# A change to a kernel

A Trainium2 kernel in Tile for eight cores. Each change is traced through the code before it is run; then its result is given, and at the end why.

## The inputs

From the reference program:

~~~python
kernel_name = 'mk_macaron_d1_jaxref_r8_a7a9cc'
~~~

The reference program's inputs, by name, type and shape, before any split over the cores:

~~~text
L0_attn_x: bfloat16 [8, 512, 128]
L0_attn_w_qkv: bfloat16 [192, 128]
L0_attn_w_proj: bfloat16 [128, 128]
L0_attn_q_gain: bfloat16 [16]
L0_ffn_router_w: bfloat16 [8, 128]
L0_ffn_rg: bfloat16 [8, 128, 512]
L0_ffn_ru: bfloat16 [8, 128, 512]
L0_ffn_rd: bfloat16 [8, 512, 128]
L0_ffn_sg: bfloat16 [128, 1024]
L0_ffn_su: bfloat16 [128, 1024]
L0_ffn_sd: bfloat16 [1024, 128]
~~~

## The kernel

This version passes the check below. Parts that the changes do not touch are left out, as marked.

~~~python
import contextlib
import itertools
import numpy as np
import ml_dtypes
import concourse.bass as bass
from concourse import mybir
AF = mybir.ActivationFunctionType
ALU = mybir.AluOpType
AX = mybir.AxisListType
BF = mybir.dt.bfloat16
F16 = mybir.dt.float16
F32 = mybir.dt.float32
I32 = mybir.dt.int32
EPS = float(np.finfo(np.float32).eps)
GRP = [list(range(8))]
W = 104
CAP = 640.0
OFF = 1000.0
ASC = 1.0 / 64
GMAX = 21.0
def input_shard_spec():
    return {"L0_attn_x": (("core_a", "core_b", "hbm"), None, None)}
def bc(ap, axis, n):
    u = ap.unsqueeze(axis)
    shape = list(u.shape)
    shape[axis] = n
    return u.to_broadcast(shape)
def kernel(tc, ins, outs):
    nc = tc.nc
    V, A, G, T, S = nc.vector, nc.scalar, nc.gpsimd, nc.tensor, nc.sync
# ... lines 31 to 34 left out
    c16 = np.concatenate([np.eye(128), ut, np.ones((128, 128)), np.tile(np.arange(W)[None] - OFF, (128, 1)), ut - 1.0,
                          np.tile(np.arange(128)[None], (128, 1)), tok, np.tile(128.0 * np.arange(6)[None], (128, 1)),
                          np.tile((np.arange(16) > 0)[None], (128, 1))], 1).astype(np.float16)
# ... lines 38 to 41 left out
    tie = np.tile((-1e-30 * np.arange(8))[None], (128, 1))
# ... lines 43 to 45 left out
    c32 = np.concatenate([np.eye(128), cs, tie, selh, np.tile(640.0 * np.arange(8)[None], (128, 1))], 1).astype(np.float32)
# ... lines 47 to 50 left out
    with tc.sbuf_pool(name="w", bufs=1) as wp, tc.sbuf_pool(name="a", bufs=1) as ap, tc.sbuf_pool(name="s", bufs=2) as sp:
      if True:
        x0 = wp.tile([128, 4, 128], BF, name="x0")
        vpid = V.partition_id()
        dum = wp.tile([128, 1], F32, name="dum")
# ... lines 56 to 59 left out
        k16 = wp.tile([128, NC16], F16, name="k16")
        A.dma_start(out=k16[:, 0:384], in_=c16_d[:, 0:384])
        A.dma_start(out=k16[:, 384:NC16], in_=c16_d[:, 384:NC16])
        rw = wp.tile([8, 128], BF, name="rw")
        S.dma_start(out=rw[:], in_=ins["L0_ffn_router_w"][:, :])
        k32 = wp.tile([128, 212], F32, name="k32")
        A.dma_start(out=k32[:], in_=c32_d[:, :])
        tw = wp.tile([64, 5, 128], BF, name="tw")
        S.dma_start(out=tw[:, 0:3, :], in_=ins["L0_attn_w_qkv"].rearrange("(k p) h -> p k h", p=64))
        S.dma_start(out=tw[:, 3:5, :], in_=ins["L0_attn_w_proj"].rearrange("(k p) h -> p k h", p=64))
        sg = wp.tile([128, 1024], BF, name="sg")
        su = wp.tile([128, 1024], BF, name="su")
        sd = wp.tile([128, 8, 128], BF, name="sd")
# ... lines 73 to 75 left out
        gain_b = wp.tile([128, 16], BF, name="gain_b")
        S.dma_start(out=gain_b[:], in_=ins["L0_attn_q_gain"][:].unsqueeze(0).to_broadcast([128, 16]))
        pid = S.partition_id()
        rmask = wp.tile([128, 16], F32, name="rmask")
        S.dma_start(out=rmask[:], in_=tri_d[bass.ds(pid, 1), :].to_broadcast([128, 16]))
        eg = wp.tile([128, 1, 512], BF, name="eg")
        eu = wp.tile([128, 1, 512], BF, name="eu")
        ed = wp.tile([128, 4, 128], BF, name="ed")
# ... lines 84 to 86 left out
        rg = wp.tile([128, 8, 512], BF, name="rg")
        ru = wp.tile([128, 8, 512], BF, name="ru")
        rd = wp.tile([128, 8, 4, 128], BF, name="rd")
        def load_experts():
            for e in range(8):
                S.dma_start(out=rg[:, e], in_=ins["L0_ffn_rg"][e])
                S.dma_start(out=ru[:, e], in_=ins["L0_ffn_ru"][e])
                S.dma_start(out=rd[:, e], in_=ins["L0_ffn_rd"][e].rearrange("(p c) h -> p c h", c=4))
# ... lines 95 to 99 left out
        thr, rst = k16[:, o + 320:o + 326], k16[:, o + 326:o + 342]
        id16, u16, one16, iot = k16[:, 0:128], k16[:, 128:256], k16[:, 256:384], k16[:, 384:384 + W]
        QX = [ap.tile([128, 4, 128], F16, name="Q%d" % i) for i in range(2)]
        KS = [ap.tile([128, 4, 128], F16, name="K%d" % i) for i in range(2)]
        for t in QX + KS:
            G.memset(t[:], 0.0)
        for s in range(2):
            G.memset(KS[s][:].rearrange("p i (g c) -> p i g c", g=4)[:, :, :, 9 * s + 8:9 * s + 9], 1.0)
        KT = [[ap.tile([128, 512], F16, name="KT%d%d" % (s, g)) for g in range(4)] for s in range(2)]
        for t in KT[0] + KT[1]:
            G.memset(t[:], 0.0)
        va = ap.tile([128, 4, 4, 9], F16, name="va")
        G.memset(va[:], 1.0)
        rwT = wp.tile([128, 8], F32, name="rwT")
        rwb = wp.tile([128, 8], BF, name="rwb")
        rsum = wp.tile([128, 8], F32, name="rsum")
        idb = wp.tile([128, 128], BF, name="idb")
        V.tensor_copy(idb[:], id16)
        oneb = wp.tile([128, 128], BF, name="oneb")
        V.tensor_copy(oneb[:], one16)
        with tc.psum_pool(name="pp0", bufs=1) as pp0:
            pr = pp0.tile([128, 8], BF, name="pr", tag="m")
# ... lines 122 to 124 left out
            ps = pp0.tile([128, 8], F32, name="ps", tag="m2")
            T.matmul(ps[:], lhsT=oneb[:], rhs=rwb[:], start=True, stop=True)
            V.tensor_copy(rsum[:], ps[:])
        def rsqrt(v, n, iters, nm):
            *_, y = rsqrt_steps(v, n, iters, nm)
            return y
        def rsqrt_steps(v, n, iters, nm):
            y = sp.tile([128, n], F32, name="ry" + nm, tag="ry%d" % n)
            t = sp.tile([128, n], F32, name="rt" + nm, tag="rt%d" % n)
            u = sp.tile([128, n], F32, name="ru" + nm, tag="ru%d" % n)
            V.tensor_scalar(t[:].bitcast(I32), v.bitcast(I32), 1, None, ALU.logical_shift_right)
            yield
            V.tensor_scalar(y[:].bitcast(I32), t[:].bitcast(I32), -1.0, float(0x5F3759DF), ALU.mult, ALU.add)
            V.tensor_scalar(u[:], v, -0.5, None, ALU.mult)
            yield
            for _ in range(iters):
# ... lines 141 to 147 left out
        epsb = wp.tile([128, 2], F32, name="epsb")
        G.memset(epsb[:, 0:1], EPS)
        G.memset(epsb[:, 1:2], 1e-5)
        def rsqrt_act(out, v, scale, col):
            A.activation(out, v, AF.Ln, scale=scale, bias=epsb[:, col:col + 1])
            A.activation(out, out, AF.Exp, scale=-0.5)
        mhalf = wp.tile([128, 4], F32, name="mhalf")
        G.memset(mhalf[:], -0.5)
        iot8 = wp.tile([128, W, 8], F16, name="iot8")
        G.tensor_copy(iot8[:], bc(iot, 2, 8))
        x1 = ap.tile([128, 4, 128], F32, name="x1")
        x2 = ap.tile([128, 4, 128], F32, name="x2")
        wTs = []
        QT = [ap.tile([128, 512], F16, name="QT%d" % X) for X in range(2)]
        gains = ap.tile([128, 16], F32, name="gains")
        gmi = ap.tile([128, 1], I32, name="gmi")
        def gain_steps():
            gm = ap.tile([128, 1], F32, name="gm")
            V.tensor_scalar(gains[:], gain_b[:], float(1.0 / np.sqrt(np.float32(8))), None, ALU.mult)
            V.tensor_reduce(gm[:], gain_b[:], axis=AX.X, op=ALU.max, apply_absolute_value=True)
            V.tensor_scalar(gm[:], gm[:], GMAX, None, ALU.is_gt)
            V.tensor_copy(gmi[:], gm[:])
        def query_transposes(a, pt):
            pq = pt([128, 2, 256], F16, "pqt")
            for X in range(2):
                for b in range(2):
                    T.transpose(pq[:, X, 128 * b:128 * b + 128], QX[X][:, 2 * a + b, :], id16)
            for X in range(2):
                (V.tensor_copy if a else A.copy)(QT[X][:, 256 * a:256 * a + 256], pq[:, X, :])
        def true_max(a, pt):
            for X in range(2):
                for g in range(4):
                    for s in range(2):
                        for i in (2 * a, 2 * a + 1):
                            n = 128 * i + 128
                            pf = pt([128, 512], F32, "pfb")
                            T.matmul(pf[:, 0:n], lhsT=QT[X][:, 128 * i:n], rhs=KT[s][g][:, 0:n], start=True, stop=True)
                            fb = sp.tile([128, 512], F32, name="fb", tag="fb")
                            V.tensor_copy(fb[:, 0:n], pf[:, 0:n])
                            G.affine_select(fb[:, n - 128:n], fb[:, n - 128:n], [[-1, 128]], ALU.is_ge, -1e30, base=0, channel_multiplier=1)
                            V.tensor_reduce(QX[X][:, i, 32 * g + 9 * s + 8:32 * g + 9 * s + 9], fb[:, 0:n], axis=AX.X, op=ALU.max, negate=True)
            query_transposes(a, pt)
        def prep(a, x, pt):
            r = slice(2 * a, 2 * a + 2)
            copy = A.copy
            def small(n, shape, dt=F32):
                return ap.tile(shape, dt, name="%s_%d" % (n, a))
            st, mv, rs = small("pst", [128, 2, 6]), small("pmv", [128, 2, 2]), small("prs", [128, 2])
            for b in range(2):
                V.bn_stats(st[:, b, :], x[:, 2 * a + b, :])
            for b in range(2):
                V.bn_aggr(mv[:, b, :], st[:, b, :])
            rsqrt_act(rs[:], mv[:, :, 1], 1.0, 1)
            yield
            h16 = small("ph16", [128, 2, 128], F16)
            if a:
                nb = small("pnb", [128, 2])
                G.tensor_tensor(nb[:], mv[:, :, 0], rs[:], ALU.mult)
                G.tensor_scalar(nb[:], nb[:], -1.0, None, ALU.mult)
                for b in range(2):
                    A.activation(h16[:, b, :], x[:, 2 * a + b, :], AF.Identity, bias=nb[:, b:b + 1], scale=rs[:, b:b + 1])
                yield
            ph = pt([128, 256], F16, "pha")
            for b in range(2):
                if a == 0:
                    V.tensor_scalar(h16[:, b, :], x[:, 2 * a + b, :], mv[:, b, 0:1], rs[:, b:b + 1], ALU.subtract, ALU.mult)
                T.transpose(ph[:, 128 * b:128 * b + 128], h16[:, b, :], id16)
            if a == 0:
                yield
            hT = small("phT", [128, 256], F16)
            copy(hT[:].rearrange("p (q b) -> p b q", b=2), ph[:].rearrange("p (b q) -> p b q", b=2))
            yield
            pq = pt([128, 2, 256], F32, "pqkv")
            for b in range(2):
                T.matmul(pq[:, b, 0:192], lhsT=hT[:, 128 * b:128 * b + 128], rhs=wTs[0][:, 0:192], start=True, stop=True)
            sq = small("psq", [128, 2, 160])
            A.activation(sq[:], pq[:, :, 0:160], AF.Square)
            kk = small("pkk", [128, 2, 4, 8])
            if a == 0:
                yield
            V.tensor_copy(kk[:], pq[:, :, 128:160].rearrange("p i (h d) -> p i h d", d=8))
            V.tensor_copy(va[:, r, :, 0:8], pq[:, :, 160:192].rearrange("p i (g d) -> p i g d", d=8))
            qv = pq[:, :, 0:128].rearrange("p i (h d) -> p i h d", d=8)
            if a:
                yield
            cs = cst[:, r]
            t1, t2 = small("pt1", [128, 2, 16, 8]), small("pt2", [128, 2, 16, 8])
            k1, k2 = small("pk1", [128, 2, 4, 8]), small("pk2", [128, 2, 4, 8])
            ss, rr_ = small("pss", [128, 40]), small("prr", [128, 40])
            V.tensor_tensor(t1[:], qv, bc(cs[:, :, 0:8], 2, 16), ALU.mult)
            V.tensor_reduce(ss[:], sq[:].rearrange("p i (h d) -> p (i h) d", d=8), axis=AX.X, op=ALU.add)
            rsqrt_act(rr_[:], ss[:], 1.0 / 8, 0)
            V.tensor_tensor(t2[:, :, :, 0:4], qv[:, :, :, 4:8], bc(cs[:, :, 8:12], 2, 16), ALU.mult)
            V.tensor_tensor(t2[:, :, :, 4:8], qv[:, :, :, 0:4], bc(cs[:, :, 12:16], 2, 16), ALU.mult)
            eng = G
            eng.tensor_tensor(k1[:], kk[:], bc(cs[:, :, 0:8], 2, 4), ALU.mult)
            eng.tensor_tensor(k2[:, :, :, 0:4], kk[:, :, :, 4:8], bc(cs[:, :, 8:12], 2, 4), ALU.mult)
            eng.tensor_tensor(k2[:, :, :, 4:8], kk[:, :, :, 0:4], bc(cs[:, :, 12:16], 2, 4), ALU.mult)
            eng.tensor_tensor(k1[:], k1[:], k2[:], ALU.add)
            yield
            rr = rr_[:].rearrange("p (i h) -> p i h", i=2)
            for s in range(2):
                dst = KS[s][:, r].rearrange("p i (g c) -> p i g c", g=4)[:, :, :, 9 * s:9 * s + 8]
                V.tensor_tensor(dst, k1[:], bc(rr[:, :, 16:20], 3, 8), ALU.mult)
            V.tensor_tensor(t1[:], t1[:], t2[:], ALU.add)
            V.tensor_tensor(rr[:, :, 0:16], rr[:, :, 0:16], bc(gains[:], 1, 2), ALU.mult)
            def assemble_q():
                for X in range(2):
                    for s in range(2):
                        dst = QX[X][:, r].rearrange("p i (g c) -> p i g c", g=4)[:, :, :, 9 * s:9 * s + 8]
                        rxs = rr[:, :, 0:16].rearrange("p i (g X s) -> p i g X s", X=2, s=2)[:, :, :, X, s]
                        src = t1[:].rearrange("p i (g X s) d -> p i g X s d", X=2, s=2)[:, :, :, X, s, :]
                        V.tensor_tensor(dst, src, bc(rxs, 3, 8), ALU.mult)
            if a:
                assemble_q()
                yield
            pk = pt([128, 2, 256], F16, "pkt")
            for s in range(2):
                for b in range(2):
                    T.transpose(pk[:, s, 128 * b:128 * b + 128], KS[s][:, 2 * a + b, :], id16)
            if a == 0:
                assemble_q()
            for g in range(4):
                for s in range(2):
                    (V.tensor_copy if a or g > 1 else A.copy)(KT[s][g][32 * g:32 * g + 32, 256 * a:256 * a + 256], pk[32 * g:32 * g + 32, s, :])
                if a and g == 1:
                    yield
                    query_transposes(a, pt)
            if a == 0:
                query_transposes(a, pt)
            yield
        i128r = wp.tile([128, 128, 8], F16, name="i128r")
        msk = wp.tile([128, 2, 128], BF, name="msk")
        w3 = tw[:].rearrange("p k (g c) -> p (k g) c", c=64)
        tab = ap.tile([64, 10, 64], F32, name="t_ab")
        tsc = ap.tile([64, 10], BF, name="t_sc")
        thp = ap.tile([64, 10], F32, name="t_thp")
        thn = ap.tile([64, 10], F32, name="t_thn")
        q1 = ap.tile([64, 10, 64], BF, name="t_q1")
        q2 = ap.tile([64, 10, 64], BF, name="t_q2")
        def tern_a():
            A.activation(tab[:], w3, AF.Abs)
        tsm = ap.tile([64, 10], F32, name="t_sm")
        def tern_b():
            V.tensor_reduce(tsm[:], tab[:], axis=AX.X, op=ALU.add)
        def tern_b2():
            V.tensor_scalar(tsc[:], tsm[:], 1.0 / 64, None, ALU.mult)
            V.tensor_scalar(tsc[:], tsc[:], float(np.float32(ml_dtypes.bfloat16(1e-8))), None, ALU.max)
            V.tensor_scalar(thp[:], tsc[:], 0.501953125, None, ALU.mult)
            V.tensor_scalar(thn[:], tsc[:], -0.501953125, None, ALU.mult)
        def tern_c(k):
            if k == 0:
                V.tensor_tensor(q1[:], w3, bc(thp[:], 2, 64), ALU.is_gt)
            else:
                V.tensor_tensor(q2[:], w3, bc(thn[:], 2, 64), ALU.is_lt)
        def tern_d():
            G.tensor_tensor(q1[:], q1[:], q2[:], ALU.subtract)
            G.tensor_tensor(q1[:], q1[:], bc(tsc[:], 2, 64), ALU.mult)
            G.tensor_tensor(q1[:], q1[:], w3, ALU.subtract)
            G.tensor_tensor(q1[:], q1[:], w3, ALU.add)
        def tern_e(pm):
            pt = pm.tile([128, 320], BF, name="t_pt", tag="m")
            q1v = q1[:].rearrange("p (k g) c -> p k (g c)", g=2)
            for k in range(5):
                T.transpose(pt[:, 64 * k:64 * k + 64], q1v[:, k, :], idb[0:64, 0:64])
            wT = wp.tile([128, 320], BF, name="wT")
            A.copy(wT[:], pt[:])
            return wT
        hd = nc.dram_tensor("hd", [8, 128, 1024], F16)
        ed_d = nc.dram_tensor("ed_d", [8, 5, 128, 128], F32)
        def gather(out, table, idx):
            G.indirect_dma_start(out=out, out_offset=None, in_=table, in_offset=bass.IndirectOffsetOnAxis(ap=idx, axis=0))
        preps = []
        alloc = {}
        def pt_(shape, dt, n):
            return alloc["pt"](shape, dt, n)
        def ffn_ep(x, y):
            with tc.psum_pool(name="epm", bufs=3) as pm, tc.psum_pool(name="epacc", bufs=1) as pacc, \
                    tc.psum_pool(name="epg", bufs=2) as pg, tc.psum_pool(name="epu", bufs=2) as pu:
                ET = mybir.EngineType
                alloc["pt"] = lambda shape, dt, n: pm.tile(shape, dt, name=n, tag="m")
                with tc.manual_schedule(engines={ET.PE, ET.Activation, ET.DVE, ET.Pool, ET.SP}):
                    ffn_ep_body(x, y, pg, pu, pacc, pm)
                big = nc.values_load(gmi[0:1, 0:1], min_val=0, max_val=1)
                with tc.If(big > 0):
                    true_max(0, pt_)
        def ffn_ep_body(x, y, pg, pu, pacc, pm):
            nm = "E"
            def small(n, shape, dt=F32):
                return sp.tile(shape, dt, name=n + nm, tag=n + nm, bufs=1)
            xT = sp.tile([128, 512], BF, name="xT" + nm, tag="xT", bufs=1)
            pt = pm.tile([128, 512], BF, name="pt" + nm, tag="m")
            for j in range(4):
                T.transpose(pt[:, 128 * j:128 * j + 128], x[:, j, :], idb[:])
            A.copy(xT[:], pt[:])
            tern_a()
            pl = pm.tile([128, 4, 8], F32, name="pl" + nm, tag="m")
            for j in range(4):
                T.matmul(pl[:, j, :], lhsT=xT[:, 128 * j:128 * j + 128], rhs=rwb[:], start=True, stop=True)
            st = small("st", [128, 4, 6])
            mv = small("mv", [128, 4, 2])
            for j in range(4):
                V.bn_stats(st[:, j, :], x[:, j, :])
            for j in range(4):
                V.bn_aggr(mv[:, j, :], st[:, j, :])
            vv = small("vv", [128, 8])
            V.tensor_scalar(vv[:, 0:4], mv[:, :, 1], 1e-5, None, ALU.add)
            V.tensor_scalar(vv[:, 4:8], mv[:, :, 1], 1.0 + EPS, EPS * 1e-5, ALU.mult, ALU.add)
            ms = small("ms", [128, 4, 8])
            V.tensor_tensor(ms[:], bc(mv[:, :, 0], 2, 8), bc(rsum[:], 1, 4), ALU.mult)
            steps = rsqrt_steps(vv[:], 8, 3, nm)
            next(steps)
            V.tensor_tensor(ms[:], bc(tieb, 1, 4), ms[:], ALU.subtract)
            next(steps)
            L = small("L", [128, 4, 8])
# ... lines 363 to 377 left out
            V.tensor_tensor(mk[:], L[:], bc(m2[:], 2, 8), ALU.is_ge)
            *_, rs = steps
            mall = small("mall", [128, 8, 32], F16)
            hx = small("hx", [128, 4, 2, 128], F16)
            with tc.collective(replica_groups=GRP, shared_outs=[mall[:], hd[:, :, :]], sems=2) as cc:
# ... lines 383 to 385 left out
                for j in range(4):
                    V.tensor_scalar(h32[:, j, :], x[:, j, :], mv[:, j, 0:1], rs[:, j:j + 1], ALU.subtract, ALU.mult)
                A.copy(hx[:, :, 0, :], h32[:])
                tern_b()
                V.tensor_tensor(hx[:, :, 1, :], h32[:], hx[:, :, 0, :], ALU.subtract)
                cc.wait_inc(rm, inc, acquire=[mall[:]])
                inc2 = cc.remote_dma_broadcast_einops(hd[:, :, :], hx[:].rearrange("p j k c -> p (j k c)"), remote_sem=rh, repeat="R p f -> S R p f")
# ... lines 393 to 395 left out
            for k in range(2):
                ph = pm.tile([128, 512], F16, name="ph%d" % k + nm, tag="m")
                for j in range(4):
                    T.transpose(ph[:, 128 * j:128 * j + 128], hx[:, j, k, :], id16)
                hTk = sp.tile([128, 512], F16, name="hT%d" % k + nm, tag="hT%d" % k, bufs=1)
                A.copy(hTk[:], ph[:])
                hT.append(hTk)
            def gate_up(i, gT, N, wg, wu, cw):
                pgt = pg.tile([128, 512], F32, name="g" + i + nm, tag="g")
                put = pu.tile([128, 512], F32, name="u" + i + nm, tag="u")
                for dst, w in ((pgt, wg), (put, wu)):
                    for c in range(cw):
                        for k in range(2):
                            T.matmul(dst[:, N * c:N * c + N], lhsT=w(c), rhs=gT[k], start=(k == 0), stop=(k == 1))
                return pgt, put
            def product(i, gu, act, eng):
                sl = sp.tile([128, 512], F32, name="sl" + i + nm, tag="sl")
                A.activation(sl[:], gu[0][:], AF.Silu)
                a32 = sp.tile([128, 512], F32, name="a32" + i + nm, tag="a32", bufs=6)
                V.tensor_tensor(a32[:], gu[1][:], sl[:], ALU.mult)
                def split():
                    A.copy(act[0], a32[:])
                    eng.tensor_tensor(act[1], a32[:], act[0], ALU.subtract)
                return split
            sgv, suv = (w[:].rearrange("p (m c) -> p c m", c=8) for w in (sg, su))
            acts = [sp.tile([128, 8, 512], BF, name="acts%d" % k + nm, tag="acts%d" % k, bufs=1) for k in range(2)]
            def shared_gu(c):
                return gate_up("s%d" % c, [h[:] for h in hT], 512, lambda _: sgv[:, c, :], lambda _: suv[:, c, :], 1)
            def shared_prod(c, gu, eng):
                return product("s%d" % c, gu, [acts[k][:, c, :] for k in range(2)], eng)
# ... lines 426 to 433 left out
            pr = pm.tile([128, 16, 2], F32, name="pr" + nm, tag="m")
            T.matmul(pr[:], lhsT=um1, rhs=bc(M2[:], 2, 2), start=True, stop=False, skip_group_check=True)
            T.matmul(pr[:, :, 1], lhsT=id16, rhs=me[:, :, 0], start=False, stop=False, skip_group_check=True)
            T.matmul(pr[:], lhsT=one16, rhs=bc(Ci[:], 2, 2), start=False, stop=True, skip_group_check=True)
            gu = shared_gu(0)
# ... lines 439 to 450 left out
            Bs = [sp.tile([128, 128, 8], F16, name="B%d" % q + nm, tag="B%d" % q, bufs=1) for q in range(4)]
            def onehot(q):
                V.tensor_tensor(Bs[q][:], i128r[:], bc(lo[:, 8 * q:8 * q + 8], 1, 128), ALU.is_equal)
            onehot(0)
            gd = small("gd", [128, 32, 5], F16)
            V.tensor_tensor(gd[:], ge[:, :, 0:5], ge[:, :, 1:6], ALU.subtract)
            AV = small("AV", [128, 32, 2, 5], F16)
            V.tensor_tensor(AV[:], bc(gd[:], 2, 2), bc(mt[:], 3, 5), ALU.mult)
            pi = pm.tile([128, 2, 5], F32, name="pi" + nm, tag="m")
# ... lines 460 to 464 left out
            acc = pacc.tile([128, 4, 128], F32, name="acc" + nm, tag="acc")
            def warm(n):
                for _ in range(n):
                    T.matmul(acc[:].rearrange("p j h -> p (j h)"), lhsT=id16, rhs=hT[0][:], start=True, stop=True, skip_group_check=True)
            gu2 = shared_gu(2)
            idx = small("idx", [128, 5], I32)
# ... lines 471 to 473 left out
            gx = [sp.tile([128, 256], F16, name="gx%d" % t, tag="gx%d" % t, bufs=1) for t in range(5)]
# ... lines 475 to 490 left out
            def stage_t(t):
                ph = pm.tile([128, 2, 128], F16, name="phg%d" % t + nm, tag="m")
                for k in range(2):
                    T.transpose(ph[:, k, :], gx[t][:, 128 * k:128 * k + 128], id16)
                gTs[t] = sp.tile([128, 2, 128], F16, name="gT%d" % t, tag="gT", bufs=3)
                V.tensor_copy(gTs[t][:], ph[:])
            def stage_g(t):
                gus[t] = gate_up("e%d" % t, [gTs[t][:, k, :] for k in range(2)], 128, lambda c: egv[:, c, :], lambda c: euv[:, c, :], 4)
            def stage_p(t):
                acs[t] = [sp.tile([128, 4, 128], BF, name="ace%d%d" % (k, t), tag="ac%d" % k, bufs=3) for k in range(2)]
                splits[t] = product("e%d" % t, gus[t], [a[:].rearrange("p c t -> p (c t)") for a in acs[t]], V)
            def stage_e(t):
                pe = pm.tile([128, 128], F32, name="pe%d" % t + nm, tag="m")
                for k in range(2):
                    for c in range(4):
                        T.matmul(pe[:], lhsT=acs[t][k][:, c, :], rhs=ed[:, c, :], start=(c == 0 and k == 0), stop=(c == 3 and k == 1))
                A.copy(eo[:, t, :], pe[:])
            def shared_down(c):
                for j in range(4):
                    for k in range(2):
                        T.matmul(acc[:, j, :], lhsT=acts[k][:, c, 128 * j:128 * j + 128], rhs=sd[:, c, :], start=(c == 0 and j == 0 and k == 0), stop=(c == 7 and k == 1), skip_group_check=True)
            with tc.collective(replica_groups=GRP, shared_outs=[ed_d[:, :, :, :]], sems=5) as cc:
                incs = []
                def send(t0, t1):
                    incs.append(cc.remote_dma_broadcast_einops(ed_d[:, t0:t1], eo[:, t0:t1, :], remote_sem=cc.sems[len(incs)], repeat="R p t f -> S R t p f", exact_deps=True))
# ... lines 516 to 523 left out
                pf = pm.tile([128, 4, 8], F32, name="pf" + nm, tag="m")
                full = pf[:].rearrange("p (a b) e -> p a b e", a=2)
                mk4 = mk[:].rearrange("p (a b) e -> p a b e", b=2)
                for b in range(2):
                    T.matmul(full, lhsT=u16, rhs=bc(mk4[:, :, b, :], 2, 2), start=(b == 0), stop=False, skip_group_check=True)
                T.matmul(full[:, :, 1, :], lhsT=id16, rhs=mk4[:, :, 0, :], start=False, stop=False, skip_group_check=True)
                for b in range(2):
                    T.matmul(full[:, 1, :, :], lhsT=one16, rhs=bc(mk4[:, 0, b, :], 1, 2), start=False, stop=False, skip_group_check=True)
# ... lines 532 to 568 left out
                eq2 = small("eq2", [128, 4, 8])
                V.tensor_tensor(eq2[:], mk[:], eq[:], ALU.subtract)
                V.tensor_tensor(vs[:, :, 0, :], val[:], eq[:], ALU.mult)
                V.tensor_tensor(vs[:, :, 1, :], val[:], eq2[:], ALU.mult)
# ... lines 573 to 594 left out
            rb = [sp.tile([128, 128], F32, name="rb%d" % i, tag="rb%d" % i, bufs=1) for i in range(8)]
# ... lines 596 to 610 left out
            def combine(a):
                for k, dst in ((0, ys), (1, y)):
                    for j in (2 * a, 2 * a + 1):
                        V.scalar_tensor_tensor(dst[:, j, :], rb[2 * j + k][:], w12[:, j, k:k + 1], ys[:, j, :], ALU.mult, ALU.add)
            def shared_half(a):
                V.scalar_tensor_tensor(ys[:, 2 * a:2 * a + 2, :], acc[:, 2 * a:2 * a + 2, :], 0.5, x[:, 2 * a:2 * a + 2, :], ALU.mult, ALU.add)
# ... lines 617 to 633 left out
        def attn_ffn(x):
            ET = mybir.EngineType
# ... lines 636 to 638 left out
            def small(n, shape, dt=F32):
                return ap.tile(shape, dt, name=n + nm)
# ... lines 641 to 649 left out
            STt = sp.tile([128, 2, 2, 8, 128], F16, name="STg", tag="acts1", bufs=1)
            ST = [STt[0:W, a] for a in range(2)]
            oh = [[small("oh%d%d" % (a, b), [128, W, 8], F16) for b in range(2)] for a in range(2)]
            ohw = [[sp.tile([128, 8, W], F16, name="ohw%d%d" % (a, b), tag="a32", bufs=6) for b in range(2)] for a in range(2)]
            ev = [small("ev%d" % a, [W, 8, 128], F16) for a in range(2)]
            x3 = [small("x3%d" % a, [128, 256], BF) for a in range(2)]
            evt = sp.tile([128, 2, 8, 256], BF, name="every", tag="acts0", bufs=1)
# ... lines 657 to 661 left out
            with tc.psum_pool(name="tacc", bufs=1) as pacc, tc.psum_pool(name="tm", bufs=1) as pm:
                yp = [pacc.tile([128, 2, 16, 9], F32, name="yp%d" % a, tag="acc%d" % a) for a in range(2)]
                counts, rks = {}, {}
                def gather_in(a, f, ohs, tag):
                    pd = (pm if tag in ("m", "n") else pacc).tile([128, 4, W], F32, name="pd", tag=tag)
                    for b in range(2):
                        T.matmul(pd[:], lhsT=hs[a][:, b, :], rhs=ohs[b][:, :, 4 * f:4 * f + 4].rearrange("p c e -> p e c"), start=(b == 0), stop=(b == 1))
                    return pd
                def transp(a, b, ohs, tag):
                    pw = (pm if tag in ("m", "n") else pacc).tile([128, 8, 128], F16, name="pw", tag=tag)
                    for e in range(8):
                        T.transpose(pw[0:W, e, :], ohs[b][:, e, :], id16)
                    return pw
                def chain(a, tags):
# ... lines 676 to 678 left out
                    def pt(shape, dt, n):
                        k[0] += 1
                        tag = tags[k[0] % len(tags)]
                        return (pm if tag in ("m", "n") else pacc).tile(shape, dt, name="%s%d" % (n, a), tag=tag)
                    rc = ap.tile([128, 2, 16], F32, name="rc%d" % a)
                    V.reciprocal(rc[:], yp[a][:, :, :, 8])
                    yn = ap.tile([128, 2, 128], F16, name="yn%d" % a)
# ... lines 686 to 691 left out
                    yT = ap.tile([128, 256], F16, name="yT%d" % a)
                    copy(yT[:], py[:])
                    ysq = ap.tile([128, 256], F16, name="ysq%d" % a)
                    if a:
                        A.activation(ysq[:], py[:], AF.Square)
                    else:
                        V.tensor_tensor(ysq[:], yT[:], yT[:], ALU.mult)
                    yield
                    pp = pt([128, 258], F32, "pp")
                    yv = yT[:].rearrange("p (q b) -> p b q", b=2)
                    sv = ysq[:].rearrange("p (q b) -> p b q", b=2)
# ... lines 703 to 706 left out
                    v2 = ap.tile([128, 2], F32, name="v2%d" % a)
                    V.tensor_scalar(v2[:], pp[:, 256:258], 1.0 / 128, EPS, ALU.mult, ALU.add)
                    ry = ap.tile([128, 2], F32, name="ry%d" % a)
                    G.tensor_tensor(ry[:], v2[:], mhalf[:, 0:2], ALU.pow)
                    yield
                    st = ap.tile([128, 2, 6], F32, name="st%d" % a)
                    xc = ap.tile([128, 2, 128], F32, name="xc%d" % a)
                    vv = ap.tile([128, 2], F32, name="vv%d" % a)
                    rs = ap.tile([128, 2], F32, name="rs%d" % a)
                    nmean = ap.tile([128, 2], F32, name="nmean%d" % a)
                    for b in range(2):
                        j = 2 * a + b
                        V.scalar_tensor_tensor(x2[:, j, :], pp[:, 128 * b:128 * b + 128], ry[:, b:b + 1], x[:, j, :], ALU.mult, ALU.add)
                        if a:
                            V.bn_stats(st[:, b, :], x2[:, j, :])
                            V.bn_aggr(mv[:, j, :], st[:, b, :])
                            V.tensor_scalar(nmean[:, b:b + 1], mv[:, j, 0:1], -1.0, None, ALU.mult)
                    if a == 0:
                        for b in range(2):
                            V.bn_stats(st[:, b, :], x2[:, 2 * a + b, :])
                        yield
                        for b in range(2):
                            V.bn_aggr(mv[:, 2 * a + b, :], st[:, b, :])
                    V.tensor_scalar(vv[:], mv[:, r, 1], 1e-5, None, ALU.add)
                    if a:
                        yield
                    G.tensor_tensor(rs[:], vv[:], mhalf[:, 0:2], ALU.pow)
                    for b in range(2):
                        if a:
                            A.activation(xc[:, b, :], x2[:, 2 * a + b, :], AF.Identity, bias=nmean[:, b:b + 1])
                        else:
                            V.tensor_scalar(xc[:, b, :], x2[:, 2 * a + b, :], mv[:, 2 * a + b, 0:1], None, ALU.subtract)
                        if a and b == 0:
                            yield
                    yield
                    px = pt([128, 256], F32, "px")
                    for b in range(2):
                        T.transpose(px[:, 128 * b:128 * b + 128], xc[:, b, :], id32)
                    xcT = ap.tile([128, 256], F32, name="xcT%d" % a)
                    copy(xcT[:], px[:])
                    for b in range(2):
                        if a:
                            A.activation(hs[a][:, b, :], xc[:, b, :], AF.Identity, scale=rs[:, b:b + 1])
                        else:
                            V.tensor_scalar(hs[a][:, b, :], xc[:, b, :], rs[:, b:b + 1], None, ALU.mult)
                    yield
                    pl = pt([128, 2, 8], F32, "pl")
                    for b in range(2):
                        T.matmul(pl[:, b, :], lhsT=xcT[:, 128 * b:128 * b + 128], rhs=rwT[:], start=True, stop=True)
# ... lines 756 to 759 left out
                    V.tensor_tensor(eq[:, r], L[:, r], bc(m1[:, r], 2, 8), ALU.is_equal)
                    ph = pt([128, 256], F16, "ph")
                    for b in range(2):
                        T.transpose(ph[:, 128 * b:128 * b + 128], hs[a][:, b, :], id16)
                    copy(hT[a], ph[:])
                    yield
                    if a == 0:
                        yield
                    pk = pt([128, 24], F32, "pk")
                    lrk = pk[:, 0:16].rearrange("p (b e) -> p b e", b=2)
                    for b in range(2):
                        T.matmul(lrk, lhsT=u16, rhs=bc(mk[:, 2 * a + b, :], 1, 2), start=(b == 0), stop=False, skip_group_check=True)
                    T.matmul(lrk[:, 1, :], lhsT=id16, rhs=mk[:, 2 * a, :], start=False, stop=True, skip_group_check=True)
                    for b in range(2):
                        T.matmul(pk[:, 16:24], lhsT=one16, rhs=mk[:, 2 * a + b, :], start=(b == 0), stop=(b == 1), skip_group_check=True)
                    rk = rks[a] = ap.tile([128, 2, 8], F16, name="rk%d" % a)
                    V.scalar_tensor_tensor(rk[:], mk[:, r], -OFF, lrk, ALU.mult, ALU.add)
                    V.tensor_copy(lr[:, a, :], pk[:])
                    if a:
                        V.tensor_tensor(cnt[:], lr[:, 0, 16:24], lr[:, 1, 16:24], ALU.add)
# ... lines 780 to 791 left out
                    for f in range(2):
                        pd = gather_in(a, f, oh[a], tags[f % len(tags)])
                        (V.tensor_copy if f else copy)(hg[a][:, 4 * f:4 * f + 4, :], pd[:])
                        yield
                def units_of(a):
                    for gp in range(2):
                        kt = 2 * a + 1
                        yield a, gp, [(X, s, kt, 128 * kt, 128, True) for X in range(2) for s in range(2)]
                        for kt in range(2 * a, -1, -1):
                            for X in range(2):
                                yield a, gp, [(X, s, kt, 256 * a, 256, kt == 2 * a) for s in range(2)]
                started = [False, False]
                def scores(psc, a, gp, pieces):
                    sc = psc.tile([128, 2, 512], F32, name="sc", tag="gu")
                    for gi in range(2):
                        g, o = 2 * gp + gi, 0
                        for X, s, kt, q0, N, diag in pieces:
                            T.matmul(sc[:, gi, o:o + N], lhsT=KT[s][g][:, 128 * kt:128 * kt + 128], rhs=QT[X][:, q0:q0 + N], start=True, stop=True)
                            o += N
                    return sc
                def expo(sc, a, gp, pieces):
                    P = sp.tile([128, 2, 512], BF, name="P", tag="P", bufs=5)
                    A.activation(P[:], sc[:], AF.Exp)
                    return P
                def masks(P, a, gp, pieces):
                    o = 0
                    for i, (X, s, kt, q0, N, diag) in enumerate(pieces):
                        blk = P[:, :, o:o + 128]
                        if diag and i % 2:
                            G.affine_select(blk, blk, [[0, 2], [1, 128]], ALU.is_ge, 0.0, base=0, channel_multiplier=-1)
                        elif diag:
                            V.tensor_tensor(blk, blk, msk[:], ALU.mult)
                        o += N
                def values(P, a, gp, pieces):
                    for gi in range(2):
                        g, o = 2 * gp + gi, 0
                        for X, s, kt, q0, N, diag in pieces:
                            for c in range(N // 128):
                                b = (q0 // 128 + c) % 2
                                T.matmul(yp[a][:, b, 4 * g + 2 * X + s, :], lhsT=P[:, gi, o:o + 128], rhs=va[:, kt, g, :], start=not started[a], stop=(kt == 0), skip_group_check=True)
                                started[a] = True
                                o += 128
                sgv, suv = (w[:].rearrange("p (m c) -> p c m", c=8) for w in (sg, su))
                def hidden(pg, pu, rhs, N, wg, wu, between, pool, after, tag="actg"):
                    pgt = pg.tile([128, 512], F32, name="g" + nm, tag="g")
                    put = pu.tile([128, 512], F32, name="u" + nm, tag="u")
# ... lines 838 to 841 left out
                    sl = sp.tile([128, 512], F16, name="sl" + nm, tag="slg", bufs=3)
# ... lines 843 to 845 left out
                    act = sp.tile([128, 512], F16, name="act" + nm, tag=tag, bufs=6 if tag == "actg" else 2)
                    if pool:
                        ups = sp.tile([128, 512], F16, name="ups" + nm, tag="upsg", bufs=3)
                        A.activation(ups[:, 0:n], put[:, 0:n], AF.Copy, scale=ASC)
                        G.tensor_tensor(act[:, 0:n], ups[:, 0:n], sl[:, 0:n], ALU.mult)
                    else:
                        V.scalar_tensor_tensor(act[:, 0:n], put[:, 0:n], ASC, sl[:, 0:n], ALU.mult, ALU.mult)
                    if after:
                        between()
                    return act
                def expert_hidden(pg, pu, e, rhs, between, pool, after, tag="actg"):
                    rgv, ruv = (w[:, e].rearrange("p (m c) -> p c m", c=4) for w in (rg, ru))
                    return hidden(pg, pu, rhs, W, [rgv[:, c, :] for c in range(4)], [ruv[:, c, :] for c in range(4)], between, pool, after, tag)
                def expert_down(pe, e, act):
                    for c in range(4):
                        T.matmul(pe[0:W, e % 4, :], lhsT=act[:, W * c:W * c + W], rhs=rd[:, e, c, :], start=(c == 0), stop=(c == 3), skip_group_check=True)
                acc = [None, None]
                def first(a):
                    if acc[a] is None:
                        acc[a] = pacc.tile([128, 2, 128], F32, name="acc%d" % a + nm, tag="acc%d" % a)
                        return True
                    return False
                pes = {}
                def up(pg, pu, a, u, between, pool, after):
                    if u < 4:
                        return hidden(pg, pu, hT[a], 256, [sgv[:, 2 * u + i, :] for i in range(2)], [suv[:, 2 * u + i, :] for i in range(2)], between, pool, after)
                    return expert_hidden(pg, pu, u - 4, hg[a][:, u - 4, :], between, pool, after)
                def down(a, u, act):
# ... lines 874 to 880 left out
                    if e % 4 == 0:
                        pes[a] = pm.tile([128, 4, 128], F32, name="pe%d" % a, tag="n")
                    expert_down(pes[a], e, act)
                    if e % 4 == 3:
                        A.copy(ev[a][:, e - 3:e + 1, :], pes[a][0:W])
                def scatter(a, es=range(8), bs=range(2)):
                    for e in es:
                        for b in bs:
                            st_ = first(a)
                            T.matmul(acc[a][:, b, :], lhsT=ST[a][:, b, e, :], rhs=ev[a][:, e, :], start=st_, stop=(e == 7), skip_group_check=True)
                def finish_half(a):
                    V.scalar_tensor_tensor(x3[a][:].rearrange("p (b h) -> p b h", b=2), acc[a][:], 0.5 / ASC, x2[:, 2 * a:2 * a + 2, :], ALU.mult, ALU.add)
                    send(a)
                def weights():
                    vv2 = small("vv2", [128, 4])
                    V.tensor_scalar(vv2[:], mv[:, :, 1], 1.0 + EPS, EPS * 1e-5, ALU.mult, ALU.add)
                    rs2 = small("rs2", [128, 4])
                    G.tensor_tensor(rs2[:], vv2[:], mhalf[:], ALU.pow)
                    dd = small("dd", [128, 4])
                    V.tensor_tensor(dd[:], m2, m1, ALU.subtract)
                    yield
                    V.tensor_tensor(dd[:], dd[:], rs2[:], ALU.mult)
                    counts["cc"].wait_inc(counts["cc"].sems[0], 16, acquire=[call[:]])
                    counts["cm"].__exit__(None, None, None)
                    cm = small("cm", [128, 8, 8])
                    V.tensor_tensor(cm[:], call[:].rearrange("p r e -> p e r"), bc(rmask[:, 0:8], 1, 8), ALU.mult)
# ... lines 907 to 914 left out
                    V.scalar_tensor_tensor(wa[:], fv, CAP, eq[:], ALU.is_lt, ALU.mult)
                    V.tensor_scalar(wb[:], wb[:], 0.5, None, ALU.mult)
                    V.tensor_tensor(wa[:], wb[:], wa[:], ALU.subtract)
                    yield
                    th = small("th", [128, 4])
                    A.activation(th[:], dd[:], AF.Tanh, scale=0.5)
                    V.tensor_tensor(wa[:], wa[:], bc(th[:], 2, 8), ALU.mult)
                    V.tensor_tensor(wv[:], wa[:], wb[:], ALU.add)
                    yield
                    yield
                    for a in range(2):
                        for b in range(2):
                            (G if a else V).tensor_tensor(ohw[a][b][:], oh[a][b][:].rearrange("p c e -> p e c"), bc(wv[:, 2 * a + b, :], 2, W), ALU.mult)
                    yield
                    yield
# ... lines 930 to 939 left out
                def send(a):
                    with tc.collective(replica_groups=GRP, shared_outs=[every[a]], sems=1) as cc:
                        (recv,) = cc.sems
                        cc.remote_dma_broadcast_einops(every[a], x3[a][:], remote_sem=recv, repeat="R p f -> S p R f")
                        cc.wait_inc(recv, 16, acquire=[every[a]])
                    S.dma_start(out=out_d.rearrange("r (a p b) h -> a p r (b h)", a=2, b=2)[a], in_=every[a])
                def step(g):
                    return next(g, "end") is None
                def overflow(pg, pu):
                    acc2 = pacc.tile([128, 512], F32, name="acc2", tag="acc1")
                    wo = sp.tile([128, 4, 8], F16, name="wo", tag="wo")
# ... lines 951 to 953 left out
                    pw = pm.tile([8, 4, 128], F16, name="pwo", tag="m")
                    for j in range(4):
                        T.transpose(pw[:, j, :], wo[:, j, :], id16)
                    wt = sp.tile([8, 512], F16, name="wto", tag="wto")
                    V.tensor_copy(wt[:], pw[:].rearrange("p j c -> p (j c)"))
                    for e in range(8):
                        pb = pm.tile([128, 512], F32, name="pbo", tag="m")
                        T.matmul(pb[:], lhsT=id16[0:8, e:e + 1].to_broadcast([8, 128]), rhs=wt[:], start=True, stop=True)
                        rgv, ruv = (w[:, e].rearrange("p (m c) -> p c m", c=4) for w in (rg, ru))
                        for c in range(4):
                            act = hidden(pg, pu, hTa[:], 512, [rgv[:, c, :]], [ruv[:, c, :]], lambda: None, False, False, "act2")
                            V.tensor_tensor(act[:], act[:], pb[:], ALU.mult)
                            T.matmul(acc2[:], lhsT=rd[:, e, c, :], rhs=act[:], start=(e + c == 0), stop=(e + c == 10), skip_group_check=True)
                    o32 = sp.tile([128, 512], F32, name="o32", tag="fb")
                    V.tensor_scalar(o32[:], acc2[:], 0.5 / ASC, None, ALU.mult)
                    po = pm.tile([128, 512], F32, name="po", tag="m")
                    for j in range(4):
# ... lines 971 to 974 left out
                alloc["pt"] = lambda shape, dt, n: pm.tile(shape, dt, name=n, tag=next(turn))
                with contextlib.ExitStack() as region:
                    region.enter_context(tc.manual_schedule(engines=man))
                    with tc.psum_pool(name="psc", bufs=2) as psc:
                        units = list(units_of(0)) + list(units_of(1))
                        sc = scores(psc, *units[0])
                        late = []
                        for n, u in enumerate(units):
                            P = expo(sc, *u)
                            if n + 1 < len(units):
                                sc = scores(psc, *units[n + 1])
                            if n >= 8:
                                step(c0)
                            masks(P, *u)
                            if n < 5:
                                step(preps[0])
                            if n == 0:
                                step(preps[0])
                            if n == 4:
                                region.close()
                                big = nc.values_load(gmi[0:1, 0:1], min_val=0, max_val=1)
                                with tc.If(big > 0):
                                    true_max(1, pt_)
                                region.enter_context(tc.manual_schedule(engines=man))
                            late.append((P,) + u)
                            if len(late) > 2:
                                values(*late.pop(0))
                    A.preload_act_table_set("silu_and_others")
                    with tc.psum_pool(name="tpg", bufs=2) as pg, tc.psum_pool(name="tpu", bufs=2) as pu:
                        queue = []
                        wg = weights()
                        def between(n):
                            if n == 5:
                                step(c0)
                            if n != 3:
                                step(c1)
                            if n >= 9 and n != 10:
                                step(wg)
                        order = [(0, u) for u in range(12)] + [(1, u) for u in range(4, 12)] + [(1, u) for u in range(4)]
                        for v in late:
                            values(*v)
                        step(c1)
                        for n, (a, u) in enumerate(order):
                            act = up(pg, pu, a, u, lambda: between(n), n in (2, 3, 7, 8, 9, 11, 12, 13, 20), n >= 12)
# ... lines 1019 to 1034 left out
~~~

## The check

Each version is built for the chip and then run in the instruction-level simulator with its race detector on. The run must end, and the outputs must be finite and agree with the reference within bounds. A version can fail by a data race, a semaphore race, a deadlock, NaN or inf, wrong values, a read of memory that it has not written, or a refusal by the build. The simulator fills memory that was never written with NaN and refuses most reads of bytes that still belong to an earlier tile. Tile gives a tile its slot at its first write; tiles of one tag take their slots in the order in which the code first writes them, while other ready work may be reordered; a deadlock over slots is found when the kernel is built. The race detector takes semaphore waits and drains, with what follows from them, as order. Queue order serves between TensorE's matmuls and transposes, except in the row-tile case below; on another engine it does not order a compute instruction's write after an earlier compute instruction's read, whatever the distance. It also counts as data races, when nothing orders them, two engines on one PSUM bank and 32-partition quadrant, reads included; two matmuls from different row tiles of one tiling mode into one bank and quadrant; and two Pool instructions in which different Q7 cores both read or both write the same 16 partitions, the cores being counted from each operand's start partition. A wait on an engine's compute instruction covers its earlier compute instructions. Most reads of SBUF or PSUM bytes last written under another tensor's name are refused, padding included.

## Change 1, to the kernel above

~~~diff
--- before.py
+++ after.py
@@ -168,12 +168,13 @@
             V.tensor_scalar(gm[:], gm[:], GMAX, None, ALU.is_gt)
             V.tensor_copy(gmi[:], gm[:])
         def query_transposes(a, pt):
-            pq = pt([128, 2, 256], F16, "pqt")
+            if a:
+                pqb = pt([128, 2, 256], F16, "pqtb")
             for X in range(2):
+                pq = pqb[:, X, :] if a else pt([128, 256], F16, "pqt%d" % X)
                 for b in range(2):
-                    T.transpose(pq[:, X, 128 * b:128 * b + 128], QX[X][:, 2 * a + b, :], id16)
-            for X in range(2):
-                (V.tensor_copy if a else A.copy)(QT[X][:, 256 * a:256 * a + 256], pq[:, X, :])
+                    T.transpose(pq[:, 128 * b:128 * b + 128], QX[X][:, 2 * a + b, :], id16)
+                (V.tensor_copy if a or X else A.copy)(QT[X][:, 256 * a:256 * a + 256], pq[:, 0:256])
         def true_max(a, pt):
             for X in range(2):
                 for g in range(4):
@@ -200,17 +201,12 @@
             rsqrt_act(rs[:], mv[:, :, 1], 1.0, 1)
             yield
             h16 = small("ph16", [128, 2, 128], F16)
+            for b in range(2):
+                (G if a else V).tensor_scalar(h16[:, b, :], x[:, 2 * a + b, :], mv[:, b, 0:1], rs[:, b:b + 1], ALU.subtract, ALU.mult)
             if a:
-                nb = small("pnb", [128, 2])
-                G.tensor_tensor(nb[:], mv[:, :, 0], rs[:], ALU.mult)
-                G.tensor_scalar(nb[:], nb[:], -1.0, None, ALU.mult)
-                for b in range(2):
-                    A.activation(h16[:, b, :], x[:, 2 * a + b, :], AF.Identity, bias=nb[:, b:b + 1], scale=rs[:, b:b + 1])
                 yield
             ph = pt([128, 256], F16, "pha")
             for b in range(2):
-                if a == 0:
-                    V.tensor_scalar(h16[:, b, :], x[:, 2 * a + b, :], mv[:, b, 0:1], rs[:, b:b + 1], ALU.subtract, ALU.mult)
                 T.transpose(ph[:, 128 * b:128 * b + 128], h16[:, b, :], id16)
             if a == 0:
                 yield
@@ -236,7 +232,8 @@
             ss, rr_ = small("pss", [128, 40]), small("prr", [128, 40])
             V.tensor_tensor(t1[:], qv, bc(cs[:, :, 0:8], 2, 16), ALU.mult)
             V.tensor_reduce(ss[:], sq[:].rearrange("p i (h d) -> p (i h) d", d=8), axis=AX.X, op=ALU.add)
-            rsqrt_act(rr_[:], ss[:], 1.0 / 8, 0)
+            if a == 0:
+                rsqrt_act(rr_[:], ss[:], 1.0 / 8, 0)
             V.tensor_tensor(t2[:, :, :, 0:4], qv[:, :, :, 4:8], bc(cs[:, :, 8:12], 2, 16), ALU.mult)
             V.tensor_tensor(t2[:, :, :, 4:8], qv[:, :, :, 0:4], bc(cs[:, :, 12:16], 2, 16), ALU.mult)
             eng = G
@@ -245,6 +242,8 @@
             eng.tensor_tensor(k2[:, :, :, 4:8], kk[:, :, :, 0:4], bc(cs[:, :, 12:16], 2, 4), ALU.mult)
             eng.tensor_tensor(k1[:], k1[:], k2[:], ALU.add)
             yield
+            if a:
+                rsqrt_act(rr_[:], ss[:], 1.0 / 8, 0)
             rr = rr_[:].rearrange("p (i h) -> p i h", i=2)
             for s in range(2):
                 dst = KS[s][:, r].rearrange("p i (g c) -> p i g c", g=4)[:, :, :, 9 * s:9 * s + 8]
@@ -261,15 +260,19 @@
             if a:
                 assemble_q()
                 yield
-            pk = pt([128, 2, 256], F16, "pkt")
+            if a:
+                pkb = pt([128, 2, 256], F16, "pktb")
+                pk = [pkb[:, s, :] for s in range(2)]
+            else:
+                pk = [pt([128, 256], F16, "pkt%d" % s) for s in range(2)]
             for s in range(2):
                 for b in range(2):
-                    T.transpose(pk[:, s, 128 * b:128 * b + 128], KS[s][:, 2 * a + b, :], id16)
+                    T.transpose(pk[s][:, 128 * b:128 * b + 128], KS[s][:, 2 * a + b, :], id16)
             if a == 0:
                 assemble_q()
             for g in range(4):
                 for s in range(2):
-                    (V.tensor_copy if a or g > 1 else A.copy)(KT[s][g][32 * g:32 * g + 32, 256 * a:256 * a + 256], pk[32 * g:32 * g + 32, s, :])
+                    (V.tensor_copy if a or s else A.copy)(KT[s][g][32 * g:32 * g + 32, 256 * a:256 * a + 256], pk[s][32 * g:32 * g + 32, 0:256])
                 if a and g == 1:
                     yield
                     query_transposes(a, pt)
@@ -988,8 +991,6 @@
                             masks(P, *u)
                             if n < 5:
                                 step(preps[0])
-                            if n == 0:
-                                step(preps[0])
                             if n == 4:
                                 region.close()
                                 big = nc.values_load(gmi[0:1, 0:1], min_val=0, max_val=1)
~~~

### Trace

1. The diff, hunk by hunk.
 - `query_transposes`: a=1 keeps one tile `pqtb` [128,2,256] F16. a=0 takes two tiles `pqt0` and `pqt1` [128,256], with X=0 copied by ScalarE and X=1 by VectorE.
 - `prep`, normalisation: `nb` and the two Identity activations go. a=1 writes `h16` with `G.tensor_scalar`, and a=0 writes both blocks on VectorE before `ph`.
 - `rsqrt_act(rr_...)`: for a=1 it moves past the next `yield`.
 - `pk`: a=1 keeps one tile; a=0 takes `pkt0` and `pkt1`. The KT copies are split by `s` for a=0.
 - Loop over `units`: the second `step(preps[0])` at n == 0 goes.

2. Shapes in `query_transposes`. For a=1, `pq = pqb[:, X, :]` is [128,256], and `pq[:, 128 * b:128 * b + 128]` covers 0–127 and 128–255. The copy takes `pq[:, 0:256]` into `QT[X][:, 256:512]`. For a=0 the tile itself is [128,256] and fills `QT[X][:, 0:256]`. Output and identity are F16, with even unit-step runs, so 2-byte transposes land at their own addresses, as the Trainium skill's PSUM page requires. All 256 columns are written before the copy reads them.

3. Can ScalarE and VectorE now meet in one PSUM bank? For a=0, X=0 is read by `A.copy` from `pqt0` and X=1 by `V.tensor_copy` from `pqt1`. These are separate tiles, and PSUM tiles are padded to a bank each, so while both are live the banks differ. The old KT copies used one bank with ScalarE on quadrants 0–1 and VectorE on 2–3; now s=0 is ScalarE on `pkt0` and s=1 is VectorE on `pkt1`. For a=1 every copy stays on VectorE. No pair of engines shares a bank.

4. Do the extra tiles close a slot cycle? `true_max(0, pt_)` at the end of `ffn_ep` needs the `prep(0)` results, so `prep(0)` belongs under `alloc["pt"]` on `epm`, bufs=3, tag "m". Its order is `pha`, `pqkv`, `pkt0`, `pkt1`, `pqt0`, `pqt1`. `pkt0` and `pkt1` take two slots. All their readers (the eight KT copies) are written before `pqt0`'s first transpose, so when `pqt0` waits for a slot, what it waits for is earlier in the code. `assemble_q` sits between but needs no PSUM slot. A neighbour holding "m" across its own yield would be `prep(1)` between its fourth and fifth steps (`pqkv`); that is one slot beside two, which still fits three. The lines that interleave them are left out, so only this bound is available. Within the bound there is no cycle.

5. Slots for a=1. The calls are `pha`, `pqkv`, `pktb`, `pqtb`: four before and four after, so the alternation of `next(turn)` is unchanged. `pktb` is held over the yield at g == 1 while `pqtb` is taken, in the same order as before. `c0` steps only at n >= 8, so its tiles do not come in between.

6. `G.tensor_scalar(h16[:, b, :], x[...], mv[:, b, 0:1], rs[:, b:b + 1], subtract, mult)`. All operands are SBUF: x is `x1` or equivalent, mv and rs are F32 [128,1] columns, and the output is F16. GpSimd's only printed memory bar is PSUM, which is not touched. Both pointer scalars are F32. The arithmetic (x − mean)·rs equals the former scale·x + (−mean·rs). The two b instructions cover the same 128 partitions, so each Q7 core keeps its own 16; b=0 and b=1 write different columns. `rs` comes from ScalarE in the step before, and Tile places that wait. `nb` has no remaining reader in the printed code.

7. For a=0, `h16` block 1 is now written ahead of the block 0 transpose; each transpose still follows its writer.

8. `rr_` for a=1. `ss` is written by `tensor_reduce` before the yield. After it, `rsqrt_act(rr_[:], ss[:], ...)` comes ahead of `rr = rr_[:]...` and the KS multiply. `ss` and `rr_` are singly named tiles of `ap`, so nothing overwrites them in between. The first read still follows the write. The Ln and Exp pair precedes `A.preload_act_table_set`.

9. The KT copies: `pk[s][32 * g:32 * g + 32, 0:256]` into `KT[s][g][32g:32g+32, 256a:256a+256]`. For g=3 these are partitions 96–127 on both sides, and 256 columns match 256. `pk[s]` for a=1 is a slice of `pkb`, equal to the old `pk[..., s, :]`.

10. The removed step: does `prep(1)` still finish? Its yields with a=1 are: 1 after `rs`, 2 after `h16`, 3 after `hT`, 4 after `va`, 5 after `k1`, 6 after `assemble_q`, 7 at g == 1, 8 at the end. The diff adds and removes none. Running the g=2,3 copies needs the eighth `next`.

11. Who needs it: `units_of(0)` gives 3 units per gp, so units 0–5; unit 6 is the first of a=1 and its scores are issued at n=5. `true_max(1, pt_)` stands at n=4. So eight steps are needed by n=4. Before, the loop gave 2+1+1+1+1 = 6; now it gives 5. With p steps taken ahead of the loop, the passing code needs p ≥ 2, and the new code needs p ≥ 3.

12. The value of p lies in lines left out (around 617–661). With p=3 the trips are: n=0 step 4, n=1 step 5, n=2 step 6, n=3 step 7, n=4 step 8, just ahead of `true_max(1)`. The old loop then had its last `next` return "end", which `step` tolerates. With p=2 the KT rows for g=2,3, columns 256–511, would remain at the memset 0, giving wrong scores for a=1, finite. The printed lines do not decide between the two; they show no shortfall.

13. Weighing. Banks, slots, shapes and first reads close on printed lines. The riskiest access is the a=1 read of `QT[X][:, q0:q0 + N]` for unit 6 after one step fewer; it is closed by `if n < 5: step(preps[0])` if three steps precede the loop, which the removal presumes. If not, wrong values would come first. The forecast is a pass, with wrong values as the main alternative.

Verdict before the run: it passes the check (chance of passing: 66 in 100).

### Result

The version passed the check.

## Why change 1 passed

A near version deadlocked:

~~~text
concourse.bass_interp.DeadlockException: Deadlock detected!
Tile pqt0_1450 (needed by I-1451, InstMatmult from kernel.py::174) is waiting for a slot of tag 'n' of pool 'tm' (bufs=1); all of that tag's slots are held by pkt0_1423.
If the tiles on a line above must be live at the same time, raise bufs= for their tag or give some of them another tag.
Core 0, ins I-1452, InstMatmult from kernel.py::174 deadlocked waiting for instruction I-1451, InstMatmult from kernel.py::174 to start in instruction I-1452
Core 0, ins I-1453, InstTensorCopy from kernel.py::175 deadlocked waiting for instruction I-1452, InstMatmult from kernel.py::174 to complete in instruction I-1453
[cut]
~~~

From that version to this one:

~~~diff
--- before.py
+++ after.py
@@ -169,9 +169,11 @@
             V.tensor_copy(gmi[:], gm[:])
         def query_transposes(a, pt):
+            if a:
+                pqb = pt([128, 2, 256], F16, "pqtb")
             for X in range(2):
-                pq = pt([128, 256], F16, "pqt%d" % X)
+                pq = pqb[:, X, :] if a else pt([128, 256], F16, "pqt%d" % X)
                 for b in range(2):
                     T.transpose(pq[:, 128 * b:128 * b + 128], QX[X][:, 2 * a + b, :], id16)
-                (V.tensor_copy if a or X else A.copy)(QT[X][:, 256 * a:256 * a + 256], pq[:])
+                (V.tensor_copy if a or X else A.copy)(QT[X][:, 256 * a:256 * a + 256], pq[:, 0:256])
         def true_max(a, pt):
             for X in range(2):
@@ -259,5 +261,9 @@
                 assemble_q()
                 yield
-            pk = [pt([128, 256], F16, "pkt%d" % s) for s in range(2)]
+            if a:
+                pkb = pt([128, 2, 256], F16, "pktb")
+                pk = [pkb[:, s, :] for s in range(2)]
+            else:
+                pk = [pt([128, 256], F16, "pkt%d" % s) for s in range(2)]
             for s in range(2):
                 for b in range(2):
@@ -267,5 +273,5 @@
             for g in range(4):
                 for s in range(2):
-                    (V.tensor_copy if a or s else A.copy)(KT[s][g][32 * g:32 * g + 32, 256 * a:256 * a + 256], pk[s][32 * g:32 * g + 32, :])
+                    (V.tensor_copy if a or s else A.copy)(KT[s][g][32 * g:32 * g + 32, 256 * a:256 * a + 256], pk[s][32 * g:32 * g + 32, 0:256])
                 if a and g == 1:
                     yield
~~~

The weakest place is `prep` with a=1. `query_transposes(a, pt)` runs at g == 1, before the g=2 and g=3 copies that still read `pk`. So the key tile and the query tile must be live together, in a pool built with bufs=1 per tag.

In the near version a=1 took four tiles in a row: `pkt0`, `pkt1`, `pqt0`, `pqt1`. The message names `pqt0_1450` waiting for tag 'n' of pool 'tm', whose only slot `pkt0_1423` holds. The last readers of `pkt0`, the g=2 and g=3 copies for s=0, stand in the code after the transposes into `pqt0` and after the VectorE copy that reads them. The loop runs under `tc.manual_schedule(engines=man)` (`man` is left out); with VectorE kept in code order the slot could never come free. `pkt1` was not the tile waiting, so it likely had another tag; two takes later the turn was back on 'n'. The definition of `turn` is left out.

Here `pkb = pt([128, 2, 256], F16, "pktb")` and `pqb = pt([128, 2, 256], F16, "pqtb")` take one tile each, in adjacent turns, hence on different tags, which the pass bears out although `turn` is not printed. For a=0 the split tiles are harmless, because the queries come after all eight KT copies. The rule comes from the message and the code: a tile may not wait for a slot whose holder has readers queued behind that tile's own work.

On a chip. No chip run of this version is shown, and a pass in the simulator leaves that open.

The trace in hindsight. Step 5 decided it: "four before and four after", with `pktb` held while `pqtb` is taken. It did not say that adjacent takes land on different tags, which is what the near version lost two takes apart.

Step 12 is false in "would remain at the memset 0, giving wrong scores for a=1, finite". After seven steps the generator stops at the g == 1 yield, before `query_transposes`. `QT[X][:, 256:512]` would then be unwritten at n=4, and no memset of `QT` is printed. The scores of unit 6 would read unwritten memory; the `true_max(1, pt_)` arm, if it ran, would read those columns itself before its closing `query_transposes`. Step 13 repeats it in "wrong values would come first". Step 3's "No pair of engines shares a bank" holds only of ScalarE and VectorE within one key or query tile: for a=1 TensorE writes the second half of `pqtb` after VectorE's copy of the first half from the same bank, and Tile puts these accesses in order.

Steps 5, 12 and 13 lean on left-out lines (`turn`, and the steps ahead of the loop). The pass settles that enough steps precede the loop.

To carry over. When one PSUM tile is split into several in a pool that rotates bufs=1 tags, and the engines are kept in code order, list for each piece the tiles taken before its last reader in code order, and check that none comes round to its tag.
